# A change to a kernel

A Trainium2 kernel in raw Bass. Each change is traced through the code before it is run; then its result is given, and at the end why.

## The inputs

From the reference program:

~~~python
kernel_name = 'mk_conv_seq_d2_conv_nchw256_7ca1c2'
~~~

The reference program's inputs, by name, type and shape:

~~~text
x: float32 [4, 256, 64, 64]
L0_conv_w1: float32 [16, 256]
L0_conv_b1: float32 [16]
L1_conv_weights: float32 [256, 256, 3, 3]
L1_conv_gamma: float32 [256]
L1_conv_beta: float32 [256]
~~~

## The kernel

This version passes the check below. Parts that the changes do not touch are left out, as marked.

~~~python
from contextlib import ExitStack
import numpy as np
import concourse.bass as bass
from concourse import mybir
F32 = mybir.dt.float32
F32R = mybir.dt.float32r
BF16 = mybir.dt.bfloat16
I16 = mybir.dt.int16
ALU = mybir.AluOpType
ACT = mybir.ActivationFunctionType
AX = mybir.AxisListType
ds = bass.ds
NB, C, H, W = 4, 256, 64, 64
N = H * W
CT = C // 128
KF = 16
KE = 3 * KF
KS = KE + 2
S0 = 64
MT = N // 128
QC = 512
QT = QC // 128
CH = N // QC
NT = NB * CH
GM = 2
# ... lines 26 to 32 stand in the diff
XP = 6
XB = 3
XG = MT // 4
DEN = 10.0
EPS = 1e-5
TAPS = 9
PW = W + 2
UR = 16
UN = H // UR
UP = UR // 2
VK = 4
VLEN = VK * CT * UP * PW
PADLEN = CT * (UR + 2) * PW
# ... lines 46 to 49 left out
def load_x2(sp, x2d, b, to, sems):
    view = x2d.rearrange("(b t p n) -> b t p n", t=CT, p=128, n=N)
    per = UR * W
    for k in range(UN):
        for c in range(CT):
            sp.dma_start(to[:, c, k * per:(k + 1) * per], view[b, c, :, k * per:(k + 1) * per]
                         ).then_inc(sems[k], 16)
def sign_unit(nc, act, b, u, r, r_in, due, pads, signed, tiles=range(CT)):
    lo, hi = max(u * UR - 1, 0), min((u + 1) * UR + 1, H)
    for k in range(lo // UR, (hi - 1) // UR + 1):
        act.wait_ge(r_in[k], due)
    row = lo - (u * UR - 1)
    for c in tiles:
        nc.scalar.activation(pads[u % 2][:, c, row:row + hi - lo, 1:1 + W],
                             r[:, c, lo * W:hi * W].rearrange("p (h w) -> p h w", w=W),
                             ACT.Sign).then_inc(signed, 1)
def transform_unit(nc, pad, v, v_done):
    d = [pad[:, :, k:k + 2 * UP - 1:2, :] for k in range(4)]
    nc.gpsimd.tensor_tensor(v[:, 0], d[0], d[2], ALU.subtract)
# ... lines 69 to 75 stand in the diff
    V = [v_view(An), v_view(Bn)]
    sw = [xn[:, c, TAPS * C:TAPS * C * 3 // 2].bitcast(BF16).rearrange("p (t o) -> p t o", o=C) for c in range(CT)]
    with ExitStack() as ctx:
        def sb(name, shape, dt):
            return ctx.enter_context(nc.sbuf_tensor(name, shape, dt))
        def ps(name, shape, dt=F32):
            return ctx.enter_context(nc.psum_tensor(name, shape, dt))
        def sem(name):
            return ctx.enter_context(nc.semaphore(name))
        T = [T0, sb("T1", [128, N], F32R)]
        U = [sb(f"U{k}", [128, QC], F32R) for k in range(2)]
        xh = sb("xh", [128, MT, C], F32R)
        xl = sb("xl", [128, MT, C], F32R)
        P = sb("P", [128, 2, GW], F32)
        Ph = sb("Ph", [128, RP, GW], F32R)
        Pl = sb("Pl", [128, RP, GW], F32R)
# ... lines 92 to 124 stand in the diff
        fp_done = sem("fp_done")
        f1_done = sem("f1_done")
        t_done = sem("t_done")
# ... lines 128 to 134 stand in the diff
        negm_done = sem("negm_done")
        dd_done = sem("dd_done")
# ... lines 137 to 155 stand in the diff
        xh_done = sem("xh_done")
        xl_done = sem("xl_done")
        outer_done = sem("outer_done")
        inner_done = sem("inner_done")
        PA = G * (NT - 2)
        steps = [divmod(n, G) for n in range(-LAG, NG)]
        xb = x.rearrange("(b t p n) -> b p t n", t=CT, p=128, n=N)
        def projected(t, g):
            b, q = divmod(t, CH)
            if t >= 0 and b < NB - 1 and 1 <= q <= 4 and g in (5, 12):
                return (b + 1) * SL + (q - 1) * 2 + (g == 12)
            return None
        def split_at(t, g):
            b, q = divmod(t, CH)
            if t < 0 or q not in (0, CH - 1):
                return None
            n = g + (G if q == 0 else 0) - 3
            nxt = b if q == 0 else b + 1
            if n % 3 or not 0 <= n // 3 < XG or not 0 < nxt < NB:
                return None
            return nxt * XG + n // 3
        block = ctx.enter_context(nc.Block())
        @block.sync
        def _(sp):
            def load_piece(s):
                if s >= XP:
                    sp.wait_ge(f_filled, s - XP + 1)
                b, sl = divmod(s, SL)
                sp.dma_start(xp[s % XP], xb[b, :, :, sl * 512:(sl + 1) * 512]).then_inc(xp_in[s % XP], 16)
            def load_xt(m):
                if m >= XB:
                    sp.wait_ge(xl_done, m - XB + 1)
                at = m * (4 * 128 * C)
                sp.dma_start(landed[m % XB].rearrange("p k c -> p (k c)"),
                             xt[at:at + 4 * 128 * C].rearrange("(p n) -> p n", p=128)).then_inc(xt_in[m % XB], 16)
            def load_res(t):
                b, q = divmod(t, CH)
                if t >= 2:
                    sp.wait_ge(x2_stored, 16 * (t - 1))
                sp.dma_start(xres[:, t % 2], xb[b, :, :, q * QC:(q + 1) * QC]).then_inc(xres_in[t % 2], 16)
            def scan_rows(t):
# ... lines 197 to 203 stand in the diff
                    sp.dma_start(U[t % 2][S0 + to * KF:S0 + (to + 1) * KF, :].bitcast(F32),
                                 T[b % 2][S0 + at * KF:S0 + (at + 1) * KF, s].bitcast(F32)).then_inc(us_in[t % 2], 16)
            def energy_rows(t):
                sp.wait_ge(us_in[t % 2], 48 * (t // 2 + 1))
                if t >= 2:
                    sp.wait_ge(e_done, G * (t - 1))
# ... lines 210 to 223 stand in the diff
                sp.dma_start(x2d.rearrange("(b t p n) -> b p t n", t=CT, p=128, n=N)[b, :, :, q * QC:(q + 1) * QC],
                             xres[:, t % 2]).then_inc(x2_stored, 16)
            sp.dma_start(w1s, w1r.rearrange("(t p) k -> p t k", p=128)).then_inc(w1_in, 16)
            load_piece(0)
            sp.dma_start(col[:], cols).then_inc(col_in, 16)
            for s in range(1, XP):
                load_piece(s)
            scan_rows(0)
# ... lines 232 to 238 stand in the diff
            for t in range(-1, NT):
                b, q = divmod(t, CH)
                for g in range(G):
                    if g == 1 and 0 <= t + 1 < NT:
                        energy_rows(t + 1)
                    if t == -1 and g in (2, 4, 6, 8):
# ... lines 245 to 252 stand in the diff
                        for s in range(2):
                            load_piece((b + 1) * SL + q * 2 + s)
                    if g == 9 and t + 3 < NT:
                        scan_rows(t + 3)
                    if g == 11 and 0 <= t + 1 < NT:
                        shift_rows(t + 1)
                    if t >= 0 and q == CH - 1 and b < NB - 1:
                        if g == 0:
                            for m in range(XB):
                                load_xt((b + 1) * XG + m)
                        if g in (6, 8, 12, 14):
                            load_xt((b + 1) * XG + {6: 3, 8: 4, 12: 5, 14: 6}[g])
                    if t > 0 and q == 0 and g == 2:
                        load_xt(b * XG + XG - 1)
                    if t == NT - 3 and g == 13:
                        for c in range(CT):
                            sp.dma_start(xn[:, c, 0:TAPS * C], wt[c]).then_inc(w_in, 16)
                    if t == NT - 2 and g == 4:
                        sp.wait_ge(w_signed, CT)
                        for c in range(CT):
                            sp.dma_start(xn[:, c, 0:TAPS * C], wn[c]).then_inc(w_in, 16)
# ... lines 274 to 280 stand in the diff
        def _(pe):
            held = [None]
            def project(s, bank):
                pe.wait_ge(xp_in[s % XP], 16 * (s // XP + 1))
                for c in range(CT):
                    mm = pe.matmul(bank[:, 0:512], w1s[:, c, :], xp[s % XP][:, c, :], start=c == 0, stop=c == CT - 1)
                mm.then_inc(f_filled, 1)
            def energy(e, k):
                t, g = divmod(e, G)
                b = t // CH
# ... lines 291 to 308 stand in the diff
                e, u = n + 2, n + LAG
                b = t // CH
                if u < G and u % 4 == 0:
# ... lines 312 to 318 stand in the diff
                    if held[0]:
                        pe.wait_ge(*held[0])
# ... lines 321 to 345 stand in the diff
                    else:
                        pe.wait_ge(p_done, n + 1)
                    pe.wait_ge(xl_done, b * XG + g // 2 + 1)
# ... lines 349 to 381 stand in the diff
                        held[0] = (fp_done, projected(t, g) + 1)
        @block.scalar
        def _(act):
            def exps(e):
                act.wait_ge(e_done, e + 1)
                if e >= 2:
                    act.wait_ge(pl_done, e - 1)
                mm = nc.scalar.activation(P[:, e % 2, :], ee[:], ACT.Exp)
# ... lines 390 to 402 stand in the diff
                    act.wait_ge(t_done, s - 1)
                nc.scalar.activation(Fp[s % 2][0:S0 + KE, :], bank[0:S0 + KE, 0:512], ACT.Identity,
                                     bias=col[0:S0 + KE, 0:1]).then_inc(fp_done, 1)
            act.wait_ge(col_in, 16)
            for t, g in steps:
                n = t * G + g
# ... lines 409 to 435 stand in the diff
                    nc.scalar.activation(sw[c].rearrange("p t o -> p (t o)"), xn[:, c, 0:TAPS * C],
                                         ACT.Sign).then_inc(w_signed, 1)
                if t == NT - 1 and g in (4, 6, 8, 10):
# ... lines 439 to 444 stand in the diff
                b, sl = divmod(s, SL)
                dve.wait_ge(fp_done, s + 1)
                if s >= 2:
                    dve.wait_ge(t_done, s - 1)
                if b >= 2:
                    dve.wait_ge(e_done, (b - 1) * CH * G)
                rows = slice(0, S0 + KE)
                nc.vector.tensor_copy(f1[s % 2][rows, :].bitcast(F32R), Fp[s % 2][rows, :]).then_inc(f1_done, 1)
                dve.wait_ge(f1_done, s + 1)
# ... lines 454 to 463 stand in the diff
                    dve.wait_ge(ph_done, e + 1)
# ... lines 465 to 512 stand in the diff
                    dve.wait_ge(w_signed, c + 1)
                    dve.wait_ge(xl_done, NB * XG)
                    nc.vector.tensor_copy(wk[:, c, 0, :, :], rows[0])
                    nc.vector.tensor_copy(wk[:, c, 3, :, :], rows[2])
                    nc.vector.tensor_tensor(wk[:, c, 1, :, :], rows[0], rows[2], ALU.add).then_inc(outer_done, 1)
                if part == 1:
                    dve.wait_ge(outer_done, c + 1)
                    nc.vector.tensor_tensor(wk[:, c, 2, :, :], wk[:, c, 1, :, :], rows[1],
                                            ALU.subtract).then_inc(inner_done, 1)
                if part == 2:
                    dve.wait_ge(inner_done, c + 1)
                    last = nc.vector.tensor_tensor(wk[:, c, 1, :, :], wk[:, c, 1, :, :], rows[1], ALU.add)
# ... lines 525 to 531 stand in the diff
                if u < G and u % 4 == 0:
# ... lines 533 to 547 stand in the diff
                    row_sum(t + 1)
                if projected(t, g) is not None:
                    make_t(projected(t, g))
                if t == NT - 2 and 3 <= g < 3 + 3 * CT:
                    make_weights(*divmod(g - 3, 3))
                if t == NT - 2 and g in (12, 13):
                    dve.wait_ge(w_in, 16 * 2 * CT)
# ... lines 555 to 582 stand in the diff
            for t, g in steps:
                n = t * G + g
                e = n + 2
                if 0 <= e < PA:
                    round_p(e)
                if 0 <= e < 4:
                    lower_x(4 + e)
                if g in (0, 1) and t >= 1:
                    add_x(t - 1, g)
                if split_at(t, g) is not None:
                    lower_x(split_at(t, g))
                if t == NT - 2 and g == 4:
                    pool.wait_ge(f_filled, NB * SL)
                    for k in range(2):
                        nc.gpsimd.memset((fw, tab)[k][:], 0.0).then_inc(pad_zero, 1)
                if t == NT - 1 and g in (8, 12):
# ... lines 599 to 601 left out
            for c in range(CT):
                add_x(NT - 1, c)
def convolution(nc, gb, x2d, out, shared):
# ... lines 605 to 607 left out
    xn, An, Bn, fw, tab, wk, al, sems = shared
# ... lines 609 to 614 left out
    with ExitStack() as ctx:
        def sb(name, shape, dt):
            return ctx.enter_context(nc.sbuf_tensor(name, shape, dt))
        def sem(name):
            return ctx.enter_context(nc.semaphore(name))
        xr = [xn, sb("xr1", [128, CT, N], F32), sb("xr2", [128, CT, N], F32)]
        Y = sb("Y", [128, CT, NB * N], I16)
# ... lines 622 to 630 left out
        pm = [[ctx.enter_context(nc.psum_tensor(f"pm{o}_{k}", [128, UP * W], F32)) for k in range(VK)]
              for o in range(CT)]
        g_in = sem("g_in")
        r_in = [r0_in] + [[sem(f"r_in{slot}_{k}") for k in range(UN)] for slot in (1, 2)]
# ... lines 635 to 659 left out
        def _(sp):
            sp.dma_start(g2[:], gb).then_inc(g_in, 16)
            load_x2(sp, x2d, 1, xr[1], r_in[1])
            load_x2(sp, x2d, 2, xr[2], r_in[2])
            sp.wait_ge(signed, CT * UN)
            sp.wait_ge(x2_stored, 16 * NT)
            load_x2(sp, x2d, 3, xr[0], r_in[0])
            view = x2d.rearrange("(b t p n) -> b t p n", t=CT, p=128, n=N)
            for h, home in enumerate(homes):
                c, k = divmod(h, UN)
# ... lines 670 to 676 left out
            for n, (b, c, k, r) in enumerate(pieces()):
# ... lines 678 to 682 left out
        def _(pool):
            nc.gpsimd.memset(none[:], 0.0).then_inc(none_done, 1)
            pool.wait_ge(none_done, 1)
            def unit(U, u, edges):
                pool.wait_ge(m_filled, (U - 1) * (VK * CT))
                if u == 0:
                    nc.gpsimd.tensor_tensor(pads[0][:, :, 0:1, :], none[:], none[:], ALU.add).then_inc(edge_done, 1)
                    pool.wait_ge(edge_done, edges)
                if u == UN - 1:
                    nc.gpsimd.tensor_tensor(pads[1][:, :, UR + 1:UR + 2, :], none[:], none[:],
                                            ALU.add).then_inc(edge_done, 1)
                    pool.wait_ge(edge_done, edges)
                pool.wait_ge(signed, U * CT + CT)
# ... lines 696 to 702 left out
        def _(act):
            for U in range(NB * UN):
                if U + 2 < NB * UN:
                    b, u = divmod(U + 2, UN)
                    act.wait_ge(v_done, U + 1)
                    sign_unit(nc, act, b, u, xr[SLOT[b]], r_in[SLOT[b]], 64 if b == 3 else 32, pads, signed)
                for o in range(CT):
                    n = U * CT + o
                    act.wait_ge(m_filled, VK * n + 1)
                    nc.scalar.copy(m1[:, o, :], pm[o][1][:]).then_inc(m1_done, 1)
            act.wait_ge(root_in, 1)
            nc.scalar.activation(SM(3), SM(2), ACT.Sqrt, bias=eps[:]).then_inc(root_done, 1)
            act.wait_ge(coef_done, 2)
            for b, c, k, r in pieces():
                if b:
                    act.wait_ge(r_in[SLOT[b]][k], 64 if b == 3 else 32)
                else:
                    act.wait_ge(home_in, 16 * len(homes))
                nc.scalar.activation(r, r, ACT.Identity, bias=sm[:, 9, c:c + 1]).then_inc(shift_added, 1)
        @block.tensor
        def _(pe):
            pe.wait_ge(wk_done, 1)
            with pe.Fori(0, NB * UN // 2) as h:
                for u in range(2):
                    pe.wait_ge(v_done, h * 2 + (u + 1))
                    for o in range(CT):
                        pe.wait_ge(y_done, h * (2 * CT) + (u * CT + o + 1))
                        for k in ORDER:
                            for c in range(CT):
                                for dx in range(3):
                                    mm = pe.matmul(pm[o][k][:], wk[:, c, k, dx, o * 128:(o + 1) * 128],
                                                   V[u][:, k, c, :, dx:dx + W],
                                                   start=c == 0 and dx == 0, stop=c == CT - 1 and dx == 2)
                            mm.then_inc(m_filled, 1)
        @block.vector
        def _(dve):
# ... lines 739 to 746 left out
            then(nc.vector.tensor_scalar(SM(0), al[:], 1.0 / (C * TAPS), None, ALU.mult))
            then(nc.vector.tensor_tensor(SM(1), SM(0), SM(0), ALU.mult))
            then(nc.vector.tensor_tensor(SM(5), SM(0), g2[:, 0:2], ALU.mult))
            with dve.Fori(0, NB * UN // 2) as h:
                for u in range(2):
                    for o in range(CT):
                        n = u * CT + o
                        y = Y[:, o, ds(h * (2 * PIECE) + u * PIECE, PIECE)]
                        rows = y.rearrange("p (r two w) -> p r two w", two=2, w=W)
                        dve.wait_ge(m1_done, h * (2 * CT) + (n + 1))
                        dve.wait_ge(m_filled, h * (2 * CT * VK) + (n * VK + 2))
                        nc.vector.tensor_tensor(plus[:], pm[o][2][:], m1[:, o, :], ALU.add).then_inc(half_done, 1)
                        nc.vector.tensor_tensor(minus[:], m1[:, o, :], pm[o][2][:],
                                                ALU.subtract).then_inc(half_done, 1)
                        dve.wait_ge(half_done, h * (4 * CT) + (2 * n + 2))
                        dve.wait_ge(m_filled, h * (2 * CT * VK) + (n * VK + 3))
                        nc.vector.scalar_tensor_tensor(
                            rows[:, :, 0, :], plus[:].rearrange("p (r w) -> p r w", w=W), 0.5,
                            pm[o][0][:].rearrange("p (r w) -> p r w", w=W), ALU.mult, ALU.add)
                        dve.wait_ge(m_filled, h * (2 * CT * VK) + (n * VK + 4))
                        nc.vector.scalar_tensor_tensor(
                            rows[:, :, 1, :], minus[:].rearrange("p (r w) -> p r w", w=W), 0.5,
                            pm[o][3][:].rearrange("p (r w) -> p r w", w=W), ALU.mult, ALU.subtract
# ... lines 770 to 774 left out
                                               ).then_inc(stats_done, 1)
            dve.wait_ge(stats_done, NB * UN * CT * 2)
            for c in range(CT):
                nc.vector.bn_aggr(mv[:, c, :], st[:, c, :, :].rearrange("p a s -> p (a s)")).then_inc(aggregated, 1)
            dve.wait_ge(aggregated, CT)
            nc.vector.tensor_tensor(SM(2), SM(1), mv[:, :, 1], ALU.mult).then_inc(root_in, 1)
            dve.wait_ge(root_done, 1)
            then(nc.vector.reciprocal(SM(4), SM(3)))
            then(nc.vector.tensor_tensor(SM(7), SM(5), SM(4), ALU.mult))
            then(nc.vector.tensor_tensor(SM(8), SM(7), mv[:, :, 0], ALU.mult))
            nc.vector.tensor_tensor(SM(9), g2[:, 2:4], SM(8), ALU.subtract).then_inc(coef_done, 2)
            for n, (b, c, k, r) in enumerate(pieces()):
# ... lines 787 to 793 stand in the diff
        def sem(name):
            return ctx.enter_context(nc.semaphore(name))
        with nc.sbuf_tensor("T0", [128, N], F32R) as T0:
            pass
        xn = sb("xn", [128, CT, N], F32)
        An = sb("An", [128, VLEN], BF16)
        Bn = sb("Bn", [128, VLEN], BF16)
        fw = sb("fw", [128, PADLEN // 2], F32)
        tab = sb("tab", [128, PADLEN // 2], F32)
        wk = sb("wk", [128, CT, VK, 3, C], BF16)
        al = sb("al", [128, CT], F32)
        sems = (sem("w_in"), sem("w_signed"), sem("wk_done"), sem("al_done"),
# ... lines 806 to 812 stand in the diff
    from concourse.bass_utils import run_bass_kernel_spmd as run
    f32 = np.float32
    w1, b1, w = (np.asarray(a) for a in (L0_conv_w1, L0_conv_b1, L1_conv_weights))
    w1r = np.zeros((C, 128), f32)
    cols = np.zeros((128, 2), f32)
    for base in (0, S0):
        for r, low in enumerate((0, 1, 0)):
            rows = slice(base + r * KF, base + (r + 1) * KF)
            w1r[:, rows] = w1.T
            cols[rows, 0] = b1
            cols[rows, 1] = -1.0 if low else 0.0
        cols[base + KE:base + KS, 0] = 1.0
    gb = np.concatenate([np.asarray(a).reshape(CT, 128).T for a in (L1_conv_gamma, L1_conv_beta)], axis=1)
# ... lines 826 to 838 stand in the diff
    return run(nc, [arrays], core_ids=[0]).results[0]["out"].reshape(NB, C, H, W)
~~~

## The check

Each version is built for the chip and then run in the instruction-level simulator with its race detector on. The run must end, and the outputs must be finite and agree with the reference within bounds. A version can fail by a data race, a semaphore race, a deadlock, NaN or inf, wrong values, a read of memory that it has not written, or a refusal by the build. The simulator fills memory that was never written with NaN and refuses most reads of bytes that still belong to an earlier tile. The race detector takes semaphore waits and drains, with what follows from them, as order. Queue order serves between TensorE's matmuls and transposes, except in the row-tile case below; on another engine it does not order a compute instruction's write after an earlier compute instruction's read, whatever the distance. It also counts as data races, when nothing orders them, two engines on one PSUM bank and 32-partition quadrant, reads included; two matmuls from different row tiles of one tiling mode into one bank and quadrant; and two Pool instructions in which different Q7 cores both read or both write the same 16 partitions, the cores being counted from each operand's start partition. A wait on an engine's compute instruction covers its earlier compute instructions. Most reads of SBUF or PSUM bytes last written under another tensor's name are refused, padding included.

## Change 1, to the kernel above

~~~diff
--- before.py
+++ after.py
@@ -26,7 +26,7 @@
 G = MT // GM
 NG = NT * G
 GW = GM * QC
-UM = N // GW
+SU = 2 * G
 LAG = 24
 RP = 3
 SL = N // 512
@@ -69,7 +69,7 @@
     nc.gpsimd.tensor_tensor(v[:, 1], d[1], d[2], ALU.add)
     nc.gpsimd.tensor_tensor(v[:, 2], d[2], d[1], ALU.subtract)
     nc.gpsimd.tensor_tensor(v[:, 3], d[1], d[3], ALU.subtract).then_inc(v_done, 1)
-def attention(nc, x, xt, w1r, cols, ident, wn, wt, x2d, T0, shared):
+def attention(nc, x, xt, w1r, cols, wn, wt, rd, x2d, T0, shared):
     xn, An, Bn, fw, tab, wk, al, sems = shared
     w_in, w_signed, wk_done, al_done, r0_in, pad_zero, signed, v_done, x2_stored = sems
     pads = [pad_view(fw), pad_view(tab)]
@@ -92,33 +92,32 @@
         xres = sb("xres", [128, 2, CT, QC], F32)
         tc = sb("tc", [128, CT, QC], F32)
         R = sb("R", [128, QC], F32)
-        ones = sb("ones", [2, 128], F32R)
-        rdrow = sb("rdrow", [2, QC], F32R)
-        row_h = sb("row_h", [2 * QT, 128], F32R)
-        row_l = sb("row_l", [2 * QT, 128], F32R)
-        nb = sb("nb", [128, 2, G], F32)
-        bsum = sb("bsum", [128, 2, G], F32)
-        dd = sb("dd", [128, G], F32)
-        wg = sb("wg", [128, G], F32)
-        wd = sb("wd", [128, G], F32)
+        tb = sb("tb", [128, CT, QC], F32)
+        sr = sb("sr", [128, 32], F32)
+        sh = sb("sh", [128, QT], F32R)
+        rows_t = sb("rows_t", [128, 32], F32)
+        nb = sb("nb", [128, 2, SU], F32)
+        bsum = sb("bsum", [128, 2, SU], F32)
+        dd = sb("dd", [128, SU], F32)
+        wg = sb("wg", [128, SU], F32)
+        wd = sb("wd", [128, SU], F32)
+        negm = sb("negm", [128, QT], F32)
         den = sb("den", [128, QT], F32)
         col = sb("col", [128, 2], F32)
         Fp = [xn[:, 1, k * 512:(k + 1) * 512] for k in range(2)]
         f1 = [xn[:, 1, (2 + k) * 512:(3 + k) * 512] for k in range(2)]
         w1s = xn[:, 1, 2048:2048 + CT * 128].rearrange("p (c k) -> p c k", c=CT)
-        idf = xn[:, 1, 3456:3584]
-        stp = xn[:, 1, 3584:3712]
         xp = [t[:, k * 2048:(k + 1) * 2048].bitcast(F32).rearrange("p (c n) -> p c n", c=CT)
               for t in (An, Bn) for k in range(2)]
         xp += [t[:, 0:1024].rearrange("p (c n) -> p c n", c=CT) for t in (fw, tab)]
         landed = [wk[:, :, :, :, :].rearrange("p c k x o -> p (c k x o)")[
             :, m * 8 * C:(m + 1) * 8 * C].bitcast(F32).rearrange("p (k c) -> p k c", k=4) for m in range(XB)]
-        acc = [ps(f"acc_{c}", [128, QC]) for c in range(CT)]
+        acc_t = [ps(f"acct_{c}", [128, QC]) for c in range(CT)]
+        acc_b = [ps(f"accb_{c}", [128, QC]) for c in range(CT)]
         ee = ps("ee", [128, GW])
-        sc = [ps(f"sc_{k}", [128, GW]) for k in range(2)]
+        sc = [ps(f"sc_{k}", [128, 512]) for k in range(2)]
         w1_in = sem("w1_in")
         col_in = sem("col_in")
-        idf_in = sem("idf_in")
         fill_done = sem("fill_done")
         xp_in = [sem(f"xp_in{k}") for k in range(XP)]
         f_filled = sem("f_filled")
@@ -128,7 +127,6 @@
         us_in = [sem(f"us_in{k}") for k in range(2)]
         ue_in = [sem(f"ue_in{k}") for k in range(2)]
         row_in = sem("row_in")
-        rd_in = sem("rd_in")
         s_done = sem("s_done")
         nmax_done = sem("nmax_done")
         bsum_done = sem("bsum_done")
@@ -137,19 +135,21 @@
         wg_done = sem("wg_done")
         wd_done = sem("wd_done")
         den_done = sem("den_done")
+        shift_h = sem("shift_h")
         stat_done = sem("stat_done")
-        tr_done = sem("tr_done")
-        rowh_done = sem("rowh_done")
         row_done = sem("row_done")
-        r_filled = sem("r_filled")
-        r_copied = sem("r_copied")
+        rd_out = sem("rd_out")
+        r_in = sem("r_in")
+        top_done = sem("top_done")
+        bot_done = sem("bot_done")
+        scaled = sem("scaled")
+        joined = sem("joined")
         e_done = sem("e_done")
         p_done = sem("p_done")
         ph_done = sem("ph_done")
         pl_done = sem("pl_done")
         acc_done = sem("acc_done")
         av_done = sem("av_done")
-        evac_done = sem("evac_done")
         xres_in = [sem(f"xres_in{k}") for k in range(2)]
         x2_done = sem("x2_done")
         xt_in = [sem(f"xt_in{m}") for m in range(XB)]
@@ -197,7 +197,7 @@
                 b, q = divmod(t, CH)
                 sp.wait_ge(t_done, b * SL + q + 1)
                 if t >= 2:
-                    sp.wait_ge(s_done, G * (t - 1))
+                    sp.wait_ge(s_done, SU * (t - 1))
                     sp.wait_ge(ue_in[t % 2], 16 * (t // 2))
                 s = slice(q * QC, (q + 1) * QC)
                 for to, at in ((0, 0), (1, 2), (2, 1)):
@@ -210,14 +210,20 @@
                 sp.dma_start(U[t % 2][0:KE, :].bitcast(F32), U[t % 2][S0:S0 + KE, :].bitcast(F32)).then_inc(ue_in[t % 2], 16)
             def shift_rows(t):
                 sp.wait_ge(row_done, t + 1)
-                for k, src in enumerate((row_h, row_l)):
-                    sp.dma_start(U[t % 2][KE + k:KE + k + 1, :].bitcast(F32).rearrange("k (i c) -> k i c", i=QT),
-                                 src[0:QT, :].bitcast(F32)).then_inc(row_in, 16)
+                for j in range(4):
+                    sp.dma_start(U[t % 2][KE:KS, :].bitcast(F32).rearrange("k (i c) -> k i c", i=QT)[
+                        :, :, j * 32:(j + 1) * 32], rows_t[j * 32:j * 32 + 2 * QT, :]).then_inc(row_in, 16)
                 if t >= 1:
-                    sp.wait_ge(r_filled, t)
-                for k, src in enumerate((row_h, row_l)):
-                    sp.dma_start(rdrow[k:k + 1, :].bitcast(F32).rearrange("k (i c) -> k i c", i=QT),
-                                 src[QT:2 * QT, :].bitcast(F32)).then_inc(rd_in, 16)
+                    sp.wait_ge(r_in, 16 * t)
+                for j in range(4):
+                    sp.dma_start(rd.rearrange("(i c) -> i c", i=QT)[:, j * 32:(j + 1) * 32],
+                                 rows_t[j * 32 + 2 * QT:j * 32 + 3 * QT, :]).then_inc(rd_out, 16)
+            def load_r(t):
+                sp.wait_ge(rd_out, 64 * (t + 1))
+                if t >= 1:
+                    sp.wait_ge(top_done, CT * t)
+                    sp.wait_ge(scaled, CT * t)
+                sp.dma_start(R[:], rd.rearrange("(o n) -> o n", o=1).to_broadcast([128, QC])).then_inc(r_in, 16)
             def store_x2(t):
                 b, q = divmod(t, CH)
                 sp.wait_ge(x2_done, CT * (t + 1))
@@ -232,7 +238,6 @@
             for s in range(XP, SL):
                 load_piece(s)
             scan_rows(1)
-            sp.dma_start(idf, ident).then_inc(idf_in, 16)
             for m in range(XB):
                 load_xt(m)
             load_res(0)
@@ -245,8 +250,10 @@
                         load_xt(XB + g // 2 - 1)
                     if t == 0 and g == 4:
                         load_xt(XG - 1)
-                    if g == 3 and t >= 1:
+                    if g == 4 and t >= 1:
                         store_x2(t - 1)
+                    if g == 4 and t >= 0:
+                        load_r(t)
                     if g == 5 and 0 <= t < NT - 1:
                         load_res(t + 1)
                     if g == 6 and t >= 0 and q < 4 and b < NB - 1:
@@ -274,7 +281,7 @@
                     if t == NT - 2 and g == 15:
                         sp.wait_ge(al_done, CT)
                         sp.wait_ge(wk_done, 1)
-                        sp.wait_ge(tr_done, NT)
+                        sp.wait_ge(row_in, 64 * NT)
                         load_x2(sp, x2d, 0, xn, r0_in)
             store_x2(NT - 1)
         @block.tensor
@@ -291,18 +298,20 @@
                 m = g * GM + k
                 return pe.matmul(ee[:, k * QC:(k + 1) * QC], T[b % 2][0:KS, m * 128:(m + 1) * 128],
                                  U[t % 2][0:KS, :], start=True, stop=True)
-            def scan(n, k):
-                t, u = divmod(n, G)
-                b = t // CH
-                j, i = divmod(u, QT)
-                at = j * GW + k * 512
-                return pe.matmul(sc[n % 2][:, k * 512:(k + 1) * 512], U[t % 2][S0:S0 + KE, i * 128:(i + 1) * 128],
-                                 T[b % 2][S0:S0 + KE, at:at + 512], start=True, stop=True)
-            def attend(t, g, c, k, w, p, first, last):
-                m = g * GM + k
+            def scan(v):
+                t, w = divmod(v, SU)
+                j, i = divmod(w, QT)
+                if v >= 2:
+                    pe.wait_ge(bsum_done, v - 1)
+                pe.matmul(sc[v % 2][:], U[t % 2][S0:S0 + KE, i * 128:(i + 1) * 128],
+                          T[t // CH % 2][S0:S0 + KE, j * 512:(j + 1) * 512], start=True, stop=True).then_inc(s_done, 1)
+            def attend(t, g, c, i, half):
+                k, w, p = ((0, xh, Ph), (0, xl, Ph), (1, xh, Ph), (1, xl, Ph), (0, xh, Pl), (1, xh, Pl))[i]
                 s = (t * G + g) % RP
-                return pe.matmul(acc[c][:], w[:, m, c * 128:(c + 1) * 128], p[:, s, k * QC:(k + 1) * QC],
-                                 start=first, stop=last)
+                rows = slice(half * 64, (half + 1) * 64)
+                to = (acc_t, acc_b)[half][c]
+                return pe.matmul(to[:], w[rows, g * GM + k, c * 128:(c + 1) * 128], p[rows, s, k * QC:(k + 1) * QC],
+                                 start=g == 0 and i == 0, stop=g == G - 1 and i == 5)
             pe.wait_ge(w1_in, 16)
             for t, g in steps:
                 n = t * G + g
@@ -312,7 +321,7 @@
                     for s in (u // 2, u // 2 + 1):
                         if s >= 2:
                             pe.wait_ge(fp_done, s - 1)
-                        project(s, acc[s % 2])
+                        project(s, acc_t[s % 2])
                 if 0 <= e < NG:
                     if e > 0:
                         pe.wait_ge(p_done, e)
@@ -321,25 +330,20 @@
                         held[0] = None
                     if e % G == 0:
                         pe.wait_ge(ue_in[e // G % 2], 16 * (e // G // 2 + 1))
-                        pe.wait_ge(row_in, 32 * (e // G + 1))
+                        pe.wait_ge(row_in, 64 * (e // G + 1))
                 if u < NG:
-                    if u >= 2:
-                        pe.wait_ge(bsum_done, u - 1)
                     if u % G == 0:
                         pe.wait_ge(us_in[u // G % 2], 48 * (u // G // 2 + 1))
                     if u < G and u % 4 == 0:
                         pe.wait_ge(t_done, u // 2 + 2)
                     elif u % (G * CH) == 0:
                         pe.wait_ge(t_done, (u // (G * CH) + 1) * SL)
-                for k in range(GM):
-                    if 0 <= e < NG:
-                        mm = energy(e, k)
-                        if k == GM - 1:
-                            mm.then_inc(e_done, 1)
-                    if u < NG:
-                        mm = scan(u, k)
-                        if k == GM - 1:
-                            mm.then_inc(s_done, 1)
+                if 0 <= e < NG:
+                    energy(e, 0)
+                if u < NG:
+                    scan(2 * u)
+                if 0 <= e < NG:
+                    energy(e, 1).then_inc(e_done, 1)
                 if n >= 0:
                     if n < PA:
                         pe.wait_ge(ph_done, n + 1)
@@ -349,33 +353,23 @@
                 for c in range(CT):
                     if n >= 0:
                         if g == 0 and t > 0:
-                            pe.wait_ge(evac_done, CT * (t - 1) + c + 1)
+                            pe.wait_ge(top_done, CT * (t - 1) + c + 1)
+                            pe.wait_ge(bot_done, CT * (t - 1) + c + 1)
                         if n == 0 and c == 0:
                             pe.wait_ge(fp_done, SL)
-                        for k in range(GM):
-                            attend(t, g, c, k, xh, Ph, g == 0 and k == 0, False)
-                            attend(t, g, c, k, xl, Ph, False, False)
-                        if c == 0:
-                            pe.wait_ge(pl_done, n + 1)
-                        for k in range(GM):
-                            mm = attend(t, g, c, k, xh, Pl, False, g == G - 1 and k == GM - 1)
-                        if c == 0 and g == G - 1:
-                            mm.then_inc(acc_done, 1)
-                        if c == CT - 1:
-                            mm.then_inc(av_done, 1)
-                    if c == 0 and g == 3 and t >= 0:
-                        pe.wait_ge(rd_in, 32 * (t + 1))
-                        pe.wait_ge(p_done, e + 1)
-                        pe.wait_ge(fill_done, 2)
-                        pe.matmul(ee[:, 0:QC], ones[:, :], rdrow[:, :], start=True, stop=True).then_inc(r_filled, 1)
-                        held[0] = (r_copied, t + 1)
-                    if c == 0 and g == 10 and 0 <= t + 1 < NT:
-                        pe.wait_ge(stat_done, t + 2)
-                        if 0 <= e:
-                            pe.wait_ge(p_done, e + 1)
-                        pe.wait_ge(idf_in, 16)
-                        pe.transpose(ee[:, 0:128], stp, idf).then_inc(tr_done, 1)
-                        held[0] = (row_done, t + 2)
+                        for i in range(6):
+                            if c == 0 and i == 4:
+                                pe.wait_ge(pl_done, n + 1)
+                            bot = attend(t, g, c, i, 1)
+                            top = attend(t, g, c, i, 0)
+                            if i == 5 and c == 0 and g == G - 1:
+                                bot.then_inc(acc_done, 1)
+                                top.then_inc(acc_done, 1)
+                            if i == 5 and c == CT - 1:
+                                bot.then_inc(av_done, 1)
+                                top.then_inc(av_done, 1)
+                    if c == 0 and u < NG:
+                        scan(2 * u + 1)
                     if c == 0 and projected(t, g) is not None:
                         pe.wait_ge(p_done, e + 1)
                         project(projected(t, g), ee)
@@ -390,13 +384,21 @@
                 if e < PA:
                     mm.then_inc(p_done, 1)
                 else:
-                    act.wait_ge(av_done, e - RP + 1)
+                    act.wait_ge(av_done, 2 * (e - RP + 1))
                     nc.scalar.activation(Ph[:, e % RP, :], ee[:], ACT.Exp).then_inc(p_done, 1)
-            def block_sum(n):
-                t, u = divmod(n, G)
-                act.wait_ge(nmax_done, n + 1)
-                nc.scalar.activation(sc[n % 2][:], sc[n % 2][:], ACT.Exp, bias=nb[:, t % 2, u:u + 1],
-                                     accum_out=bsum[:, t % 2, u:u + 1]).then_inc(bsum_done, 1)
+            def block_sum(v):
+                t, w = divmod(v, SU)
+                act.wait_ge(nmax_done, v + 1)
+                nc.scalar.activation(sc[v % 2][:], sc[v % 2][:], ACT.Exp, bias=nb[:, t % 2, w:w + 1],
+                                     accum_out=bsum[:, t % 2, w:w + 1]).then_inc(bsum_done, 1)
+            def copy_bottom(t, c):
+                if c == 0:
+                    act.wait_ge(acc_done, 2 * (t + 1))
+                else:
+                    act.wait_ge(av_done, 2 * G * (t + 1))
+                if t > 0:
+                    act.wait_ge(x2_done, CT * (t - 1) + c + 1)
+                nc.scalar.copy(tb[:, c, :], acc_b[c][:]).then_inc(bot_done, 1)
             def copy_f(s, bank):
                 act.wait_ge(f_filled, s + 1)
                 if s >= 2:
@@ -409,27 +411,22 @@
                 e, u = n + 2, n + LAG
                 if u < G and u % 4 == 0:
                     for s in (u // 2, u // 2 + 1):
-                        copy_f(s, acc[s % 2])
+                        copy_f(s, acc_t[s % 2])
+                if g == 0 and t >= 1:
+                    copy_bottom(t - 1, 1)
                 if 0 <= e < NG:
                     exps(e)
-                if g == 3 and t >= 0:
-                    act.wait_ge(r_filled, t + 1)
-                    if t > 0:
-                        act.wait_ge(evac_done, CT * t)
-                    nc.scalar.copy(R[:], ee[:, 0:QC]).then_inc(r_copied, 1)
                 if u < NG:
-                    block_sum(u)
-                if g == 8 and 0 <= t + 1 < NT:
+                    block_sum(2 * u)
+                if g == G - 1 and t >= 0:
+                    copy_bottom(t, 0)
+                if u < NG:
+                    block_sum(2 * u + 1)
+                if g == 9 and 0 <= t + 1 < NT:
                     act.wait_ge(dd_done, t + 2)
                     nc.scalar.activation(wg[:], dd[:], ACT.Exp).then_inc(wg_done, 1)
                 if projected(t, g) is not None:
                     copy_f(projected(t, g), ee)
-                m = split_at(t, g)
-                if m is not None:
-                    b, k = divmod(m, XG)
-                    act.wait_ge(xt_in[m % XB], 16 * (m // XB + 1))
-                    act.wait_ge(av_done, (b * CH - 1) * G + 2 * k + 2)
-                    nc.scalar.copy(xh[:, k * 4:(k + 1) * 4, :], landed[m % XB]).then_inc(xh_done, 1)
                 if t == NT - 2 and g in (0, 2):
                     c = g // 2
                     act.wait_ge(w_in, 16 * CT)
@@ -439,6 +436,7 @@
                     k, c = divmod(g // 2 - 2, CT)
                     act.wait_ge(pad_zero, 2)
                     sign_unit(nc, act, 0, k, xn, r0_in, 32, pads, signed, (c,))
+            copy_bottom(NT - 1, 1)
         @block.vector
         def _(dve):
             def make_t(s):
@@ -454,10 +452,10 @@
                 nc.vector.scalar_tensor_tensor(T[b % 2][rows, sl * 512:(sl + 1) * 512], f1[s % 2][rows, :],
                                                col[rows, 1:2], Fp[s % 2][rows, :], ALU.mult, ALU.add
                                                ).then_inc(t_done, 1)
-            def block_max(n):
-                t, u = divmod(n, G)
-                dve.wait_ge(s_done, n + 1)
-                nc.vector.tensor_reduce(nb[:, t % 2, u:u + 1], sc[n % 2][:], AX.X, ALU.max,
+            def block_max(v):
+                t, w = divmod(v, SU)
+                dve.wait_ge(s_done, v + 1)
+                nc.vector.tensor_reduce(nb[:, t % 2, w:w + 1], sc[v % 2][:], AX.X, ALU.max,
                                         negate=True).then_inc(nmax_done, 1)
             def lower(e):
                 if e < PA:
@@ -465,48 +463,50 @@
                 else:
                     dve.wait_ge(p_done, e + 1)
                 if e >= RP:
-                    dve.wait_ge(av_done, e - RP + 1)
+                    dve.wait_ge(av_done, 2 * (e - RP + 1))
                 nc.vector.tensor_tensor(Pl[:, e % RP, :], P[:, e % 2, :], Ph[:, e % RP, :].bitcast(F32),
                                         ALU.subtract).then_inc(pl_done, 1)
-            def evacuate(t, c):
-                dve.wait_ge(r_copied, t + 1)
+            def scale_top(t, c):
+                dve.wait_ge(r_in, 16 * (t + 1))
                 if c == 0:
-                    dve.wait_ge(acc_done, t + 1)
+                    dve.wait_ge(acc_done, 2 * (t + 1))
                 else:
-                    dve.wait_ge(av_done, G * (t + 1))
+                    dve.wait_ge(av_done, 2 * G * (t + 1))
                 if t > 0:
-                    dve.wait_ge(x2_done, CT * (t - 1) + c + 1)
-                nc.vector.tensor_tensor(tc[:, c, :], acc[c][:], R[:], ALU.mult).then_inc(evac_done, 1)
+                    dve.wait_ge(joined, CT * (t - 1) + c + 1)
+                nc.vector.tensor_tensor(tc[:, c, :], acc_t[c][:], R[:], ALU.mult).then_inc(top_done, 1)
             def row_max(t):
-                dve.wait_ge(nmax_done, G * (t + 1))
+                dve.wait_ge(nmax_done, SU * (t + 1))
                 if t > 0:
-                    dve.wait_ge(tr_done, t)
-                nc.vector.tensor_reduce(stp[:, 0:QT], nb[:, t % 2, :].rearrange("p (j i) -> p i j", i=QT), AX.X,
+                    dve.wait_ge(stat_done, t)
+                nc.vector.tensor_reduce(negm[:], nb[:, t % 2, :].rearrange("p (j i) -> p i j", i=QT), AX.X,
                                         ALU.min).then_inc(negm_done, 1)
                 dve.wait_ge(negm_done, t + 1)
-                for j in range(UM):
-                    last = nc.vector.tensor_tensor(dd[:, j * QT:(j + 1) * QT], stp[:, 0:QT],
+                nc.vector.tensor_copy(sh[:], negm[:]).then_inc(shift_h, 1)
+                for j in range(SL):
+                    last = nc.vector.tensor_tensor(dd[:, j * QT:(j + 1) * QT], negm[:],
                                                    nb[:, t % 2, j * QT:(j + 1) * QT], ALU.subtract)
                 last.then_inc(dd_done, 1)
             def row_sum(t):
                 dve.wait_ge(wg_done, t + 1)
-                dve.wait_ge(bsum_done, G * (t + 1))
+                dve.wait_ge(bsum_done, SU * (t + 1))
                 nc.vector.scalar_tensor_tensor(wd[:], wg[:], DEN, bsum[:, t % 2, :], ALU.mult, ALU.mult
                                                ).then_inc(wd_done, 1)
+                if t > 0:
+                    dve.wait_ge(row_done, t)
+                dve.wait_ge(shift_h, t + 1)
+                nc.vector.tensor_copy(sr[:, 0:QT], sh[:].bitcast(F32))
+                nc.vector.tensor_tensor(sr[:, QT:2 * QT], negm[:], sh[:].bitcast(F32), ALU.subtract)
                 dve.wait_ge(wd_done, t + 1)
                 nc.vector.tensor_reduce(den[:], wd[:].rearrange("p (j i) -> p i j", i=QT), AX.X,
                                         ALU.add).then_inc(den_done, 1)
                 dve.wait_ge(den_done, t + 1)
-                nc.vector.reciprocal(stp[:, QT:2 * QT], den[:]).then_inc(stat_done, 1)
-            def split_row(t):
-                dve.wait_ge(tr_done, t + 1)
+                nc.vector.reciprocal(sr[:, 2 * QT:3 * QT], den[:]).then_inc(stat_done, 1)
+                dve.wait_ge(stat_done, t + 1)
                 if t > 0:
-                    dve.wait_ge(row_in, 32 * t)
-                    dve.wait_ge(rd_in, 32 * t)
-                nc.vector.tensor_copy(row_h[:, :], ee[0:2 * QT, 0:128]).then_inc(rowh_done, 1)
-                dve.wait_ge(rowh_done, t + 1)
-                nc.vector.tensor_tensor(row_l[:, :], ee[0:2 * QT, 0:128], row_h[:, :].bitcast(F32),
-                                        ALU.subtract).then_inc(row_done, 1)
+                    dve.wait_ge(row_in, 64 * t)
+                    dve.wait_ge(rd_out, 64 * t)
+                nc.vector.transpose(rows_t[:], sr[:]).then_inc(row_done, 1)
             def make_weights(c, part):
                 rows = [sw[c][:, 3 * k:3 * k + 3, :] for k in range(3)]
                 if part == 0:
@@ -525,7 +525,7 @@
                     if c == CT - 1:
                         last.then_inc(wk_done, 1)
             dve.wait_ge(col_in, 16)
-            dve.wait_ge(fill_done, 2)
+            dve.wait_ge(fill_done, 1)
             for t, g in steps:
                 n = t * G + g
                 e, u = n + 2, n + LAG
@@ -533,15 +533,15 @@
                     for s in (u // 2, u // 2 + 1):
                         make_t(s)
                 if g == 0 and t >= 1:
-                    evacuate(t - 1, 1)
+                    scale_top(t - 1, 1)
                 if u < NG:
-                    block_max(u)
-                if g == 10 and 0 <= t + 1 < NT:
-                    split_row(t + 1)
+                    block_max(2 * u)
+                if 0 <= e - 1 < NG:
+                    lower(e - 1)
                 if g == G - 1 and t >= 0:
-                    evacuate(t, 0)
-                if 0 <= e < NG:
-                    lower(e)
+                    scale_top(t, 0)
+                if u < NG:
+                    block_max(2 * u + 1)
                 if g == 8 and 0 <= t + 1 < NT:
                     row_max(t + 1)
                 if g == 9 and 0 <= t + 1 < NT:
@@ -555,28 +555,36 @@
                     c = g - 12
                     nc.vector.tensor_reduce(al[:, c:c + 1], xn[:, c, 0:TAPS * C], AX.X, ALU.add,
                                             apply_absolute_value=True).then_inc(al_done, 1)
-            evacuate(NT - 1, 1)
+            scale_top(NT - 1, 1)
         @block.gpsimd
         def _(pool):
-            nc.gpsimd.memset(ones[:].bitcast(F32), 1.0).then_inc(fill_done, 1)
-            nc.gpsimd.memset(stp, 0.0).then_inc(fill_done, 1)
+            nc.gpsimd.memset(sr[:], 0.0).then_inc(fill_done, 1)
             def lower_x(m):
                 k = slice(m % XG * 4, (m % XG + 1) * 4)
-                if m < XG:
-                    pool.wait_ge(xt_in[m % XB], 16 * (m // XB + 1))
-                    nc.gpsimd.tensor_copy(xh[:, k, :], landed[m % XB]).then_inc(xh_done, 1)
+                pool.wait_ge(xt_in[m % XB], 16 * (m // XB + 1))
+                if m >= XG:
+                    b, r = divmod(m, XG)
+                    pool.wait_ge(av_done, 2 * ((b * CH - 1) * G + 2 * r + 2))
+                nc.gpsimd.tensor_copy(xh[:, k, :], landed[m % XB]).then_inc(xh_done, 1)
                 pool.wait_ge(xh_done, m + 1)
                 nc.gpsimd.tensor_tensor(xl[:, k, :], landed[m % XB], xh[:, k, :].bitcast(F32),
                                         ALU.subtract).then_inc(xl_done, 1)
             def round_p(e):
                 pool.wait_ge(p_done, e + 1)
                 if e >= RP:
-                    pool.wait_ge(av_done, e - RP + 1)
+                    pool.wait_ge(av_done, 2 * (e - RP + 1))
                 nc.gpsimd.tensor_copy(Ph[:, e % RP, :], P[:, e % 2, :]).then_inc(ph_done, 1)
             def add_x(t, c):
-                pool.wait_ge(evac_done, CT * t + c + 1)
+                d = CT * t + c + 1
+                pool.wait_ge(r_in, 16 * (t + 1))
+                pool.wait_ge(bot_done, d)
+                nc.gpsimd.tensor_tensor(tb[:, c, :], tb[:, c, :], R[:], ALU.mult).then_inc(scaled, 1)
+                pool.wait_ge(scaled, d)
+                pool.wait_ge(top_done, d)
+                nc.gpsimd.tensor_tensor(tb[:, c, :], tb[:, c, :], tc[:, c, :], ALU.add).then_inc(joined, 1)
+                pool.wait_ge(joined, d)
                 pool.wait_ge(xres_in[t % 2], 16 * (t // 2 + 1))
-                nc.gpsimd.tensor_tensor(xres[:, t % 2, c, :], tc[:, c, :], xres[:, t % 2, c, :],
+                nc.gpsimd.tensor_tensor(xres[:, t % 2, c, :], tb[:, c, :], xres[:, t % 2, c, :],
                                         ALU.add).then_inc(x2_done, 1)
             for m in range(4):
                 lower_x(m)
@@ -787,7 +795,7 @@
                 dve.wait_ge(shift_added, n + 1)
                 nc.vector.scalar_tensor_tensor(r, Y[:, c, b * N + k * PIECE:b * N + (k + 1) * PIECE],
                                                sm[:, 7, c:c + 1], r, ALU.mult, ALU.add).then_inc(r_done, 1)
-def build(nc, x, xt, w1r, cols, ident, wn, wt, gb, x2d, out):
+def build(nc, x, xt, w1r, cols, wn, wt, gb, rd, x2d, out):
     with ExitStack() as ctx:
         def sb(name, shape, dt):
             return ctx.enter_context(nc.sbuf_tensor(name, shape, dt))
@@ -806,7 +814,7 @@
                 [sem(f"r_in0_{k}") for k in range(UN)], sem("pad_zero"), sem("signed"), sem("v_done"),
                 sem("x2_stored"))
         shared = (xn, An, Bn, fw, tab, wk, al, sems)
-        attention(nc, x, xt, w1r, cols, ident, wn, wt, x2d, T0, shared)
+        attention(nc, x, xt, w1r, cols, wn, wt, rd, x2d, T0, shared)
         convolution(nc, gb, x2d, out, shared)
 def kernel(x, L0_conv_w1, L0_conv_b1, L1_conv_weights, L1_conv_gamma, L1_conv_beta):
     import concourse.bacc as bacc
@@ -826,13 +834,14 @@
     arrays = {
         "x": np.ascontiguousarray(np.asarray(x).reshape(-1)),
         "xt": np.ascontiguousarray(np.asarray(x).reshape(NB, C, XG, 4, 128).transpose(0, 2, 4, 3, 1).reshape(-1)),
-        "w1r": w1r, "cols": cols, "ident": np.eye(128, dtype=f32),
+        "w1r": w1r, "cols": cols,
         "wn": np.ascontiguousarray(w.reshape(CT, 128, C * TAPS)),
         "wt": np.ascontiguousarray(w.reshape(C, CT, 128, TAPS).transpose(1, 2, 3, 0).reshape(CT, 128, TAPS * C)),
         "gb": np.ascontiguousarray(gb),
     }
     nc = bacc.Bacc("TRN2", target_bir_lowering=False, num_devices=1)
     args = [nc.dram_tensor(n, a.shape, F32, kind="ExternalInput").ap() for n, a in arrays.items()]
+    args.append(nc.dram_tensor("rd", (QC,), F32, kind="Internal").ap())
     args.append(nc.dram_tensor("x2", (NB * C * N,), F32, kind="Internal").ap())
     args.append(nc.dram_tensor("out", (NB, C, N), F32, kind="ExternalOutput").ap())
     build(nc, *args)
~~~

### Trace

1. Hunks in order.
 - Constants: UM goes, SU = 2*G = 32. With MT=32 and GM=2: G=16, NT=32, CH=8, SL=8, QT=4, NG=512.
 - `attention` and `build` signatures: `ident` out, `rd` in.
 - SBUF: ones, rdrow, row_h, row_l and the views idf, stp go; tb, sr, sh, rows_t, negm come; nb, bsum, dd, wg, wd widen.
 - PSUM: acc becomes acc_t and acc_b; sc shrinks to 512 columns.
 - Semaphores: new rd_out, r_in, top_done, bot_done, scaled, joined, shift_h.
 - SP: s_done thresholds, shift_rows in four DMAs, rd stores, load_r, store_x2 moved to g=4, row_in replaces tr_done.
 - PE: scans of one 512 block, attend in two 64-row halves, both extra ee uses removed.
 - ACT: copy_bottom, two block sums per step, wg moved to g=9, xh copy removed.
 - DVE: two block maxima, lower(e-1), scale_top, sr and transpose.
 - Pool: memset sr, xh copy for every m, three-step add_x. Host: arguments.

2. Space. PSUM banks: 2 acc_t + 2 acc_b + 2 ee + 2 sc = 8. SBUF bytes: xn 32768, An+Bn 16896, fw+tab 9504, wk 12288, al 8, T1 16384, U 4096, xh+xl 65536, P 8192, Ph+Pl 24576, xres 8192, tc 4096, tb 4096, R 2048, sr+rows_t 256, nb+bsum 512, dd+wg+wd 384, sh+negm+den 48, col 8. The total is 209888, below about 208 KiB. T0 lies under xn. It fits, with about 3 KB left.

3. Do the scans cover all keys? v=2u and 2u+1, w=v mod 32, j=w//4 in 0..7, i=w%4. For u=0..3, w=0..7 needs slices 0 and 1, and the wait is `t_done, u // 2 + 2` = 2. At u=4, w=8 gives j=2 and the wait is 4. sc[v%2] is reused after `bsum_done, v - 1`, which is block_sum(v-2). The row_max view `(j i) -> p i j` gives 4 by 8, and the dd loop has SL=8 pieces of 4 columns, filling all 32.

4. Row tiles. Does any bank receive two row tiles of one mode? Energy uses rows 0:50 into ee; scan uses 64:112 into sc; top uses 0:64 into acc_t; bottom uses 64:128 into acc_b. Project spans all 128 rows, into acc_t before `fp_done, SL`, or into ee guarded by p_done and held. No bank mixes the two 64-row tiles. Each acc bank starts at g=0, i=0 and stops at g=15, i=5; the six entries give xh·Ph, xl·Ph, xh·Pl for both k.

5. Could a wait on acc_done or av_done pass with one half missing? Both last matmuls increment, and every threshold doubled: `2 * (e - RP + 1)`, `2 * (t + 1)`, `2 * G * (t + 1)`, and in `lower_x` `2 * ((b * CH - 1) * G + 2 * r + 2)`. A later bottom increment standing in for an earlier top one would need completion out of order. The TensorE page of the Trainium skill says matmuls start and end in program order even across concurrent tiles. The check also lets a wait cover earlier instructions of the engine. The counts are exact in that reading; a detector that drops order between row tiles for increments remains a small risk.

6. Statistics, tile 0. row_max(0) at n=-8 waits nmax_done 32; block_max(31) was issued at u=15, n=-9. negm is written, then awaited by negm_done 1; sh increments shift_h; dd follows. ACT computes wg at g=9 after dd_done 1, and row_sum waits for it. sr columns 0:4 take sh, 4:8 the residual after `shift_h`, 8:12 the reciprocal; `stat_done` precedes the transpose. Columns 12:32 were zeroed by Pool and DVE waits `fill_done, 1`. Every byte read is written.

7. Reuse for tile 1. negm and sh rewrite after `stat_done, t`, and the reciprocal follows their readers. sr rewrites after `row_done, t`. rows_t rewrites after row_in 64 and rd_out 64. dd rewrites after row_sum(0) has waited on wg. For bsum of tile 2, ACT has first run exps of tile 0, whose e_done follows row_in, hence row_done and wd. nb of tile 2 follows DVE's own wg_done wait.

8. Transpose layout. Each 32-by-32 block gives rows_t[32j+k, r] = sr[32j+r, k], the DVE block form the Trainium skill describes. Rows 32j..32j+7 are shift high for i=0..3, then low. The destination `[:, :, j * 32:(j + 1) * 32]` is 2x4x32 against 8x32: 256 elements each, in k-then-i order. The passing load already paired 1x4x128 with 4x128, so exact rank was not required, though a merged partition dimension is somewhat different. Dim 0 steps one row on both sides. The rd side is 4x32 on both sides and puts i*128+j*32+r in place. The broadcast source is permitted to repeat.

9. rd and R. shift_rows(0) issues 4 stores, rd_out 64. load_r(0) at t=0, g=4 waits 64. shift_rows(1) at g=11 waits r_in 16 before overwriting rd. load_r(1) waits top_done 2 and scaled 2, the two DVE and two Pool reads of R for tile 0. For t=31, load_r waits rd_out 2048, equal to all stores. A new batch on row_in is issued only after DVE waited for the previous 64, so batches do not mix.

10. tb and tc. copy_bottom(t,c) waits x2_done CT*(t-1)+c+1, the last Pool read of tb. scale_top waits joined with the same count, the last read of tc. Pool waits scaled, then joined, between its dependent operations. PE's restart at g=0 waits both top_done and bot_done per c.

11. Is there a cycle at g=15? PE needs pl_done n+1, from lower(n) at step n-1, and finishes c=0. ACT's copy_bottom(t,0) and DVE's scale_top(t,0) then pass, before block_sum(2u+1) and block_max(2u+1). The PE scan 2u+1 needs only bsum_done 2u, from the previous step. At g=0, av_done 32(t+1) comes from the finished step. Exps(e) needs pl_done n+1, also from the earlier step. At n=510 lower(511) is issued, so the last step has its Pl. There is no cycle.

12. xh on Pool. For m=8, av_done must reach 2*(7*16+2): tiles 0..3 of xh have had their last read. Block r=4 at g=15 needs step 9; r=5,6,7 run at g=2,5,8 before PE needs them at 10,12,14. SP's reload of landed waits on xl_done, which follows the xh copy. store_x2(t-1) at g=4 precedes load_res(t+1), whose wait is 16*t.

13. At NT-2, g=15, `row_in, 64 * NT` is met by shift_rows(31) issued at g=11. stp and idf are gone from xn, and the Fp, f1, w1s readers are covered through wk_done. Removed r_copied, evac_done and tr_done have no printed waiter left.

14. Weighing: no certain fault appears. The riskiest new access is the pair of 64-row accumulation streams read by ACT and DVE, closed by `act.wait_ge(acc_done, 2 * (t + 1))` and its DVE twin, with separate banks. Residual doubts are the merged-shape DMA and increments across row tiles. The forecast is that the version passes.

Verdict before the run: it passes the check (chance of passing: 77 in 100).

### Result

The version passed the check.

## Why change 1 passed

A near version failed with a data race:

~~~text
RaceCondition: Single-core race (core 0)
READ(R) without proper synchronization with prior op WRITE(R) that updates r_in to 480, but this READ only waited on r_in >= 464. The prior op is SDMA packets on HWDGE queue of SP (qSPDynamicHW) engines 0,1,2,3,4,5,6,7,8,9,10,11,12,13,14,15 (#521 on engine 0).
Prior Instruction I-984 :  SP DMACopy wait:S[scaled]>=58 out=[dt.float32@R_set:[[512, 128], [1, 512]]] in=[dt.float32@rd_set:[[0, 128], [1, 512]]] queue=qSPDynamicHW mode=Copy oob_is_err=True cce_op=AluOpType.bypass single_packet=False ant_dge_precooked=True  update:S[r_in]+=16
[cut]
~~~

From that version to this one:

~~~diff
--- before.py
+++ after.py
@@ -577,4 +577,5 @@
             def add_x(t, c):
                 d = CT * t + c + 1
+                pool.wait_ge(r_in, 16 * (t + 1))
                 pool.wait_ge(bot_done, d)
                 nc.gpsimd.tensor_tensor(tb[:, c, :], tb[:, c, :], R[:], ALU.mult).then_inc(scaled, 1)
~~~

The easiest break is Pool's first read of `R`. SP fills `R` by DMA, and Pool multiplies `tb` by it in `add_x`. `pool.wait_ge(bot_done, d)` comes from ACT's `copy_bottom`, which never waits on `r_in`. The wait on `top_done`, whose producer did wait on `r_in`, comes only after the multiply. `pool.wait_ge(r_in, 16 * (t + 1))` closes the gap.

The near version lacks exactly that line. Its message names the DMA waiting `scaled` >= 58 = CT*29, so it is `load_r(29)`, raising `r_in` to 480. The reader had only 464, tile 28's value. The reader is not printed; it is likely `add_x(29, 0)`.

The code explains why tile 29 comes first. Up to tile 28, `round_p(e)` precedes `add_x` in the same step. Its `p_done` follows ACT's `block_sum(2 * u + 1)` of the step before (g=15), which follows DVE's `block_max(2 * u + 1)` of that step, which was issued after `scale_top` and its `r_in` wait. At t=30, g=0, e is 482, past PA=480, so no `round_p` runs. `copy_bottom(29, 0)` precedes that `block_sum`, so `bot_done` does not carry the order.

The rule comes from the message: a read must be ordered after the DMA's write, here by a wait that covers the DMA's full increment. The DMA page agrees.

On a chip. No chip run of this version is shown, and a pass in the simulator leaves that open.

The trace in hindsight. The forecast was right, but the deciding access was never closed. Step 9 orders the next write of `R` after its readers through `top_done` and `scaled`; step 10 lists "Pool waits scaled, then joined". Neither quotes the `r_in` wait that orders Pool's read after the load, and step 14 ranks the accumulation streams as riskiest.

The recount holds: 209888 bytes, 2048 on `rd_out`, 2*(7*16+2) on `av_done`, e up to 511.

The pass settles, for the checker, the merged-shape DMA doubt of step 8 and the row-tile increment doubt of step 5. Step 5 rests on the TensorE page's program-order completion. Step 2 omits any padding the allocator may add; the build accepted the total.

To carry over. When a broadcast tile starts arriving by DMA and two engines read it, check that each reader has the load's full count before its own first read. An order borrowed from another instruction can vanish in the last trips, as `round_p` does at PA.
